# A change to a kernel

A Trainium2 kernel in raw Bass. Each change is traced through the code before it is run; then its result is given, and at the end why.

## The inputs

From the reference program:

~~~python
kernel_name = 'mk_flamingo_gated_d1_seqx_r8_929d22'
~~~

The reference program's inputs, by name, type and shape:

~~~text
x: float32 [8, 128, 128]
ctx_1024: float32 [8, 128, 128]
g_xattn: float32 [1]
g_ffn: float32 [1]
L0_xattn_Wk: float32 [128, 128]
L0_xattn_Wv: float32 [128, 128]
L0_xattn_bv: float32 [128]
L0_xattn_Wq: float32 [128, 128]
L0_xattn_bq: float32 [128]
L0_xattn_Wo: float32 [128, 128]
L0_xattn_bo: float32 [128]
L0_ffn_router_w: float32 [128, 16]
L0_ffn_expert_bias: float32 [16]
L0_ffn_shared_w1: float32 [1, 128, 512]
L0_ffn_shared_w2: float32 [1, 128, 512]
L0_ffn_shared_w3: float32 [1, 512, 128]
L0_ffn_routed_w1: float32 [16, 128, 128]
L0_ffn_routed_w2: float32 [16, 128, 128]
L0_ffn_routed_w3: float32 [16, 128, 128]
~~~

## The kernel

This version passes the check below. Parts that the changes do not touch are left out, as marked.

~~~python
from contextlib import ExitStack
import concourse.bass as bass
from concourse import mybir
F32 = mybir.dt.float32
BF16 = mybir.dt.bfloat16
I32 = mybir.dt.int32
U32 = mybir.dt.uint32
ALU = mybir.AluOpType
ACT = mybir.ActivationFunctionType
AX = mybir.AxisListType.X
P = 128
def flamingo_block(
    nc: bass.Bass,
    x: bass.AP,
    ctx_in: bass.AP,
    attn_params: bass.AP,
    row_params: bass.AP,
    shared_w: bass.AP,
    routed_w: bass.AP,
    out: bass.AP,
):
    B, S, D = x.shape
    E = routed_w.shape[0]
    H = shared_w.shape[1] // 3
    HJ = H // P
    HALF = B // 2
    SCALE = float(D) ** -0.5
    EPS = 1e-5
    TOP = 2
    DENSE = 2
    RARE = B * (E - DENSE)
    GROUP = 2
    GROUPS = RARE // GROUP
    W_RING = 16
    FIRST_DENSE = 2 * HJ
    BEFORE_LIST = FIRST_DENSE + DENSE
    CHUNKS = BEFORE_LIST + DENSE
    HID_RING = 4
    PV_BANK = (6, 2, 3, 7)
    assert S == P and D == P and HALF * P == 512 and B * E == P and RARE % GROUP == 0
    with ExitStack() as stack:
        def sb(name, shape, dt=F32):
            return stack.enter_context(nc.sbuf_tensor(name, shape, dt))
        def sem(name):
            return stack.enter_context(nc.semaphore(name))
        bank = [stack.enter_context(nc.psum_tensor(f"bank{i}", [P, 512], F32)) for i in range(8)]
# ... lines 47 to 55 left out
        ident = sb("ident", [P, P])
# ... lines 57 to 62 left out
        earlier_pair = sb("earlier_pair", [P, P], BF16)
        slot_index = sb("slot_index", [P, RARE])
        pair_int = sb("pair_int", [P, 1], I32)
        pair_f = sb("pair_f", [P, 1])
        pair_expert_int = sb("pair_expert_int", [P, 1], I32)
        pair_expert = sb("pair_expert", [P, 1])
        pair_ids = sb("pair_ids", [P, 4], BF16)
# ... lines 70 to 73 left out
        tanh_g = sb("tanh_g", [P, 2])
# ... lines 75 to 95 left out
        scores = sb("scores", [P, B, E])
# ... lines 97 to 100 left out
        chosen = sb("chosen", [P, B, E], BF16)
        gates = sb("gates", [P, 1 + B * E])
        pair_gates = gates[:, 1:1 + B * E].rearrange("p (b e) -> p b e", b=B)
        counts = sb("counts", [P, 1 + E])
# ... lines 105 to 110 left out
        is_dense = sb("is_dense", [P, 1])
        listed = sb("listed", [P, 1])
        rank = sb("rank", [P, 1])
        place = sb("place", [P, RARE + 1], BF16)
        tile_list = sb("tile_list", [4, RARE + 1], I32)
        silu_t = sb("silu_t", [P, 2, 512])
        hid = sb("hid", [P, HID_RING, 512])
        acc = sb("acc", [P, B * D])
        dense_w = sb("dense_w", [P, DENSE, 3 * P])
        tile_w = sb("tile_w", [P, W_RING, 3 * P])
        tile_silu = sb("tile_silu", [P, 2, P])
        tile_hid = sb("tile_hid", [P, 3, P])
# ... lines 123 to 129 left out
        stored = sem("stored")
# ... lines 131 to 133 left out
        route_consts_ready = sem("route_consts_ready")
# ... lines 135 to 174 left out
        route_step = sem("route_step")
# ... lines 176 to 178 left out
        listed_ready = sem("listed_ready")
        rank_done = sem("rank_done")
        place_ready = sem("place_ready")
        list_done = sem("list_done")
        list_ready = sem("list_ready")
        up_done = sem("up_done")
        silu_ready = sem("silu_ready")
        hid_ready = sem("hid_ready")
        down_done = sem("down_done")
        acc_ready = sem("acc_ready")
        dense_added = sem("dense_added")
        r_up_done = sem("r_up_done")
        r_silu_ready = sem("r_silu_ready")
        r_hid_ready = sem("r_hid_ready")
        r_down_done = sem("r_down_done")
        rare_added = sem("rare_added")
# ... lines 195 to 197 left out
        o_dram = out.rearrange("b s d -> s b d")
        acc_blocks = acc[:, :].rearrange("p (b d) -> p b d", b=B)
        def halves(h):
            return slice(h * HALF, (h + 1) * HALF)
        def twos(p):
            return slice(2 * p, 2 * p + 2)
        def half_of(k):
            return (0 if k < BEFORE_LIST else 1) if k >= FIRST_DENSE else k // HJ
        def dense_of(k):
            return (k - FIRST_DENSE) % DENSE
        def up_weights(k):
            if k < FIRST_DENSE:
                j = k % HJ
                return shared_sb[:, j * P:(j + 1) * P], shared_sb[:, H + j * P:H + (j + 1) * P]
            return dense_w[:, dense_of(k), 0:P], dense_w[:, dense_of(k), P:2 * P]
        def down_weights(k):
            if k < FIRST_DENSE:
                j = k % HJ
                return shared_sb[:, 2 * H + j * P:2 * H + (j + 1) * P]
            return dense_w[:, dense_of(k), 2 * P:3 * P]
        def down_bank(k, b):
            if k < FIRST_DENSE:
                return bank[half_of(k)]
            if k == CHUNKS - 1 and b >= 2:
                return bank[0]
            return bank[2 + dense_of(k)]
        @block.sync
        def _(sp):
            for h in range(2):
                sp.dma_start(x_sb[:, halves(h), :], x_dram[:, halves(h), :]).then_inc(x_loaded[h], 16)
            sp.dma_start(ctx_sb[:, halves(1), :], c_dram[:, halves(1), :]).then_inc(ctx_loaded[1], 16)
            sp.dma_start(shared_sb[:, :], shared_w).then_inc(shared_loaded, 16)
            sp.wait_ge(dense_index_ready, 1)
            for i in range(DENSE):
                e = sp.value_load(dense_index[0:1, i:i + 1], min_val=0, max_val=E - 1)
                sp.dma_start(dense_w[:, i, :], routed_w[bass.ds(e, 1), :, :].rearrange("e p f -> (e p) f"))\
                  .then_inc(dense_w_loaded[i], 16)
            def load_weights(t):
                if t >= W_RING:
                    sp.wait_ge(r_down_done, t - W_RING + 1)
                e = sp.value_load(tile_list[0:1, t:t + 1], min_val=0, max_val=E - 1)
                sp.dma_start(tile_w[:, t % W_RING, :], routed_w[bass.ds(e, 1), :, :].rearrange("e p f -> (e p) f"))\
                  .then_inc(tile_w_loaded[t % W_RING], 16)
            def more_groups(g):
                if g < GROUPS:
                    with sp.If(count > GROUP * g):
                        for t in range(GROUP * g, GROUP * (g + 1)):
                            load_weights(t)
                        more_groups(g + 1)
                    with sp.Else():
                        sp.wait_ge(rare_added, GROUP * g)
                else:
                    sp.wait_ge(rare_added, RARE)
            sp.wait_ge(list_ready, 1)
            count = sp.value_load(tile_list[3:4, RARE:RARE + 1], min_val=0, max_val=RARE)
            more_groups(0)
            sp.wait_ge(dense_added, DENSE * HALF)
            sp.dma_start(o_dram[:, halves(0), :], acc_blocks[:, halves(0), :]).then_inc(stored, 16)
            for q in (2, 3):
                sp.wait_ge(dense_added, (2 * DENSE - 1) * HALF + 2 * (q - 1))
                sp.dma_start(o_dram[:, twos(q), :], acc_blocks[:, twos(q), :]).then_inc(stored, 16)
            sp.wait_ge(stored, 16 * 3)
        @block.gpsimd
        def _(pool):
            pool.memset(ident[:, :], 0.0).then_inc(zeroed, 1)
            pool.wait_ge(zeroed, 1)
            pool.affine_select(out=ident[:, :], in_=ident[:, :], compare_op=ALU.not_equal, fill=1.0,
                               base=0, pattern=[[-1, P]], channel_multiplier=1).then_inc(ident_ready, 1)
            pool.memset(neg_half[:, :], -0.5).then_inc(consts_ready, 1)
            pool.memset(ones_mat[:, :], 1.0).then_inc(consts_ready, 1)
            pool.memset(ones_row[:, :], 1.0).then_inc(consts_ready, 1)
            def inverse_deviation(n, h):
                pool.wait_ge(var_ready, 2 * n + h + 1)
                pool.tensor_tensor(rstd[:, n, halves(h)], var_eps[:, n, halves(h)], neg_half[:, :], ALU.pow)\
                    .then_inc(rstd_ready, 1)
            pool.wait_ge(consts_ready, 3)
            inverse_deviation(0, 0)
            inverse_deviation(0, 1)
            pool.memset(ones_bf[:, :], 1.0).then_inc(route_consts_ready, 1)
            pool.memset(gates[:, 0:1], 0.0).then_inc(route_consts_ready, 1)
            pool.memset(pair_ids[:, 3:4], 1.0).then_inc(route_consts_ready, 1)
            pool.iota(expert_index[:, :], pattern=[[1, E]], base=0, channel_multiplier=0,
                      allow_small_or_imprecise_dtypes=True).then_inc(route_consts_ready, 1)
            pool.iota(slot_index[:, :], pattern=[[1, RARE]], base=0, channel_multiplier=0,
                      allow_small_or_imprecise_dtypes=True).then_inc(route_consts_ready, 1)
            pool.iota(pair_int[:, :], pattern=[[0, 1]], base=0, channel_multiplier=1).then_inc(route_consts_ready, 1)
            pool.iota(pair_f[:, :], pattern=[[0, 1]], base=0, channel_multiplier=1,
                      allow_small_or_imprecise_dtypes=True).then_inc(route_consts_ready, 1)
            pool.memset(earlier_pair[:, :], 1.0).then_inc(zeroed, 1)
            pool.wait_ge(zeroed, 2)
            pool.affine_select(out=earlier_pair[:, :], in_=earlier_pair[:, :], compare_op=ALU.is_gt, fill=0.0,
                               base=0, pattern=[[1, P]], channel_multiplier=-1).then_inc(route_consts_ready, 1)
            pool.wait_ge(last_part_ready, 2)
            pool.wait_ge(x_loaded[1], 16)
            pool.tensor_tensor(x2[:, B - 2:B, :], last_part[:, :, :], x_sb[:, B - 2:B, :], ALU.add).then_inc(last_x2_ready, 1)
            inverse_deviation(1, 0)
            inverse_deviation(1, 1)
        @block.scalar
        def _(act):
# ... lines 297 to 350 left out
            def share(k):
                act.wait_ge(up_done, k + 1)
                if k >= 2:
                    act.wait_ge(hid_ready, k - 1)
                nc.scalar.activation(silu_t[:, k % 2, :], bank[4 + 2 * (k % 2)][:, :], ACT.Silu).then_inc(silu_ready, 1)
            for k in range(BEFORE_LIST):
                share(k)
            def rare_silu(t):
                act.wait_ge(r_up_done, t + 1)
                if t >= 2:
                    act.wait_ge(r_hid_ready, t - 1)
                nc.scalar.activation(tile_silu[:, t % 2, :], bank[4 + t % 4][:, 0:P], ACT.Silu).then_inc(r_silu_ready, 1)
            def more_groups(g):
                if g < GROUPS:
                    with act.If(count > GROUP * g):
                        for t in range(GROUP * g, GROUP * (g + 1)):
                            rare_silu(t)
                        more_groups(g + 1)
                    with act.Else():
                        act.wait_ge(r_hid_ready, GROUP * g)
            act.wait_ge(list_ready, 1)
            count = act.value_load(tile_list[3:4, RARE:RARE + 1], min_val=0, max_val=RARE)
            more_groups(0)
            for k in range(BEFORE_LIST, CHUNKS):
                share(k)
        @block.vector
        def _(dve):
            def moments(n, src, h):
                for b in range(HALF):
                    k = HALF * h + b
                    nc.vector.bn_stats(stats[:, n, k, :], src[:, k, :]).then_inc(stats_ready, 1)
                for b in range(HALF):
                    k = HALF * h + b
                    dve.wait_ge(stats_ready, B * n + k + 1)
                    nc.vector.bn_aggr(mean_var[:, n, k, :], stats[:, n, k, :]).then_inc(moments_ready, 1)
                dve.wait_ge(moments_ready, B * n + HALF * (h + 1))
                nc.vector.tensor_scalar(var_eps[:, n, halves(h)], mean_var[:, n, halves(h), 1], EPS, None, ALU.add)\
                    .then_inc(var_ready, 1)
            def normalise(n, src, dst, blocks, ready):
                for k in blocks:
                    nc.vector.tensor_scalar(dst[:, k, :], src[:, k, :], mean_var[:, n, k, 0:1], rstd[:, n, k:k + 1],
                                            ALU.subtract, ALU.mult).then_inc(ready, 1)
            steps = [0]
            def step(ins):
                ins.then_inc(route_step, 1)
                steps[0] += 1
                dve.wait_ge(route_step, steps[0])
# ... lines 398 to 408 left out
            dve.wait_ge(route_consts_ready, 8)
            step(nc.vector.tensor_scalar(pair_expert_int[:, :], pair_int[:, :], E - 1, None, ALU.bitwise_and))
            step(nc.vector.tensor_copy(pair_expert[:, :], pair_expert_int[:, :]))
            nc.vector.tensor_copy(pair_ids[:, 0:1], pair_expert[:, :]).then_inc(route_step, 1)
            nc.vector.tensor_scalar(pair_ids[:, 1:2], pair_f[:, :], pair_expert[:, 0:1], float(S // E), ALU.subtract, ALU.mult)\
                .then_inc(route_step, 1)
            nc.vector.tensor_scalar(pair_ids[:, 2:3], pair_f[:, :], 1.0, None, ALU.add).then_inc(route_step, 1)
            steps[0] += 3
# ... lines 417 to 449 left out
            def share(k):
                dve.wait_ge(silu_ready, k + 1)
                if k >= HID_RING:
                    dve.wait_ge(down_done, k - HID_RING + 1)
                nc.vector.tensor_tensor(hid[:, k % HID_RING, :], silu_t[:, k % 2, :], bank[5 + 2 * (k % 2)][:, :], ALU.mult)\
                    .then_inc(hid_ready, 1)
            def add_residual(h):
                dve.wait_ge(down_done, HJ * (h + 1))
                nc.vector.scalar_tensor_tensor(acc_blocks[:, halves(h), :], bank[h][:, :].rearrange("p (b s) -> p b s", b=HALF),
                                               tanh_g[:, 1:2], x2[:, halves(h), :], ALU.mult, ALU.add).then_inc(acc_ready, 1)
            def add_dense(k, done):
                h, i = half_of(k), dense_of(k)
                dve.wait_ge(acc_ready, h + 1)
                if done:
                    dve.wait_ge(dense_added, done)
                for b in range(HALF):
                    if b == 0:
                        dve.wait_ge(down_done, k + 1)
                    if k == CHUNKS - 1 and b == 2:
                        dve.wait_ge(down_done, k + 2)
                    c = HALF * h + b
                    nc.vector.scalar_tensor_tensor(acc_blocks[:, c, :], down_bank(k, b)[:, b * D:(b + 1) * D],
                                                   dense_gates[:, i, c:c + 1], acc_blocks[:, c, :], ALU.mult, ALU.add)\
                        .then_inc(dense_added, 1)
# ... lines 474 to 487 left out
            step(last)
            nc.vector.tensor_tensor(chosen[:, :, :], onehot[:, 0, :, :], onehot[:, 1, :, :], ALU.add).then_inc(chosen_ready, 1)
            dve.wait_ge(chosen_ready, 1)
            step(nc.vector.scalar_tensor_tensor(pair_gates, scores[:, :, :], tanh_g[:, 1:2], chosen[:, :, :], ALU.mult, ALU.mult))
# ... lines 492 to 501 left out
            step(nc.vector.scalar_tensor_tensor(listed[:, :], is_dense[:, :], 2.0 * B * S, counts[:, 0:1], ALU.mult, ALU.is_lt))
            nc.vector.tensor_copy(place[:, RARE:RARE + 1], listed[:, :]).then_inc(listed_ready, 1)
# ... lines 504 to 509 left out
            nc.vector.tensor_scalar(place[:, 0:RARE], slot_index[:, :], rank[:, 0:1], listed[:, 0:1], ALU.is_equal, ALU.mult)\
                .then_inc(place_ready, 1)
            share(5)
            for i in range(DENSE):
# ... lines 514 to 517 left out
            share(6)
            dve.wait_ge(list_done, 1)
            nc.vector.tensor_copy(tile_list[:, :], bank[3][0:4, 128:128 + RARE + 1]).then_inc(list_ready, 1)
            share(7)
            share(8)
            add_residual(1)
            share(9)
            add_dense(8, 0)
            add_dense(9, HALF)
            def rare_hid(t):
                dve.wait_ge(r_silu_ready, t + 1)
                if t >= 3:
                    dve.wait_ge(r_down_done, t - 2)
                nc.vector.tensor_tensor(tile_hid[:, t % 3, :], tile_silu[:, t % 2, :], bank[4 + t % 4][:, P:2 * P], ALU.mult)\
                    .then_inc(r_hid_ready, 1)
            def add_rare(t):
                to = dve.value_load(tile_list[1:2, t:t + 1], min_val=0, max_val=(B - 1) * S)
                gate = dve.value_load(tile_list[2:3, t:t + 1], min_val=0, max_val=B * E)
                dve.wait_ge(r_down_done, t + 1)
                if t == 0:
                    dve.wait_ge(dense_added, DENSE * HALF)
                    dve.wait_ge(acc_ready, 2)
                else:
                    dve.wait_ge(rare_added, t)
                nc.vector.scalar_tensor_tensor(acc[:, bass.ds(to, D)], bank[t % 2][:, 0:D], gates[:, bass.ds(gate, 1)],
                                               acc[:, bass.ds(to, D)], ALU.mult, ALU.add).then_inc(rare_added, 1)
            def more_groups(g):
                if g < GROUPS:
                    with dve.If(count > GROUP * g):
                        for t in range(GROUP * g, GROUP * (g + 1)):
                            rare_hid(t)
                            if t >= 2:
                                add_rare(t - 2)
                        more_groups(g + 1)
                    with dve.Else():
                        if g:
                            add_rare(GROUP * g - 2)
                            add_rare(GROUP * g - 1)
                        dve.wait_ge(rare_added, GROUP * g)
                else:
                    add_rare(RARE - 2)
                    add_rare(RARE - 1)
                    dve.wait_ge(rare_added, RARE)
            count = dve.value_load(tile_list[3:4, RARE:RARE + 1], min_val=0, max_val=RARE)
            more_groups(0)
            share(10)
            share(11)
            add_dense(10, 0)
            add_dense(11, 3 * HALF)
        @block.tensor
        def _(pe):
            def keep_warm(n, spare=7):
                for _ in range(n):
                    nc.tensor.transpose(bank[spare][:, 0:P], ident[:, :], ident[:, :])
# ... lines 572 to 579 left out
            def turn(dst, src, h, done):
                for b in range(HALF):
                    last = nc.tensor.transpose(dst[:, b * P:(b + 1) * P], src[:, HALF * h + b, :], ident[:, :])
                last.then_inc(done, 1)
# ... lines 584 to 586 left out
            def turn_xn(h):
                pe.wait_ge(xn_ready, HALF * (h + 1))
                turn(bank[4 + h], xn, h, xn_turned)
# ... lines 590 to 639 left out
            def turn_x2n(h):
                pe.wait_ge(x2n_by_dve, 2 * (h + 1))
                pe.wait_ge(x2n_by_act, 2 * (h + 1))
                turn(bank[h], x2n, h, x2n_turned)
# ... lines 644 to 648 left out
            def share_up(k):
                if k >= 2:
                    pe.wait_ge(hid_ready, k - 1)
                h = half_of(k)
                pe.wait_ge(x2nT_ready, h + 1)
                if k >= FIRST_DENSE:
                    pe.wait_ge(dense_w_loaded[dense_of(k)], 16)
                w1, w2 = up_weights(k)
                xt = x2nT[:, h * 512:(h + 1) * 512]
                nc.tensor.matmul(bank[4 + 2 * (k % 2)][:, :], w1, xt, start=True, stop=True)
                nc.tensor.matmul(bank[5 + 2 * (k % 2)][:, :], w2, xt, start=True, stop=True).then_inc(up_done, 1)
            def share_down(k):
                pe.wait_ge(hid_ready, k + 1)
                if k == FIRST_DENSE:
                    pe.wait_ge(list_ready, 1)
                if k >= BEFORE_LIST:
                    pe.wait_ge(dense_added, HALF * (k - FIRST_DENSE - 1))
                first = k >= FIRST_DENSE or k % HJ == 0
                final = k >= FIRST_DENSE or k % HJ == HJ - 1
                for b in range(HALF):
                    opens = first and (b == 0 or (k == CHUNKS - 1 and b == 2))
                    last = nc.tensor.matmul(down_bank(k, b)[:, b * P:(b + 1) * P], hid[:, k % HID_RING, b * P:(b + 1) * P], down_weights(k),
                                            start=opens, stop=final, skip_group_check=True)
                    if b == HALF - 1 or (k == CHUNKS - 1 and b == 1):
                        last.then_inc(down_done, 1)
# ... lines 674 to 686 left out
            pe.wait_ge(route_consts_ready, 8)
# ... lines 688 to 691 left out
            share_up(4)
            share_down(3)
            share_up(5)
            share_down(4)
            pe.wait_ge(listed_ready, 1)
            nc.tensor.matmul(bank[3][:, 32:33], earlier_pair[:, :], place[:, RARE:RARE + 1], start=True, stop=True).then_inc(rank_done, 1)
            share_up(6)
            share_down(5)
            pe.wait_ge(place_ready, 1)
            nc.tensor.matmul(bank[3][0:4, 128:128 + RARE + 1], pair_ids[:, :], place[:, :], start=True, stop=True).then_inc(list_done, 1)
# ... lines 702 to 705 left out
            share_up(9)
            share_down(8)
            share_down(9)
            def rare_up(t):
                off = pe.value_load(tile_list[1:2, t:t + 1], min_val=0, max_val=(B - 1) * S)
                pe.wait_ge(tile_w_loaded[t % W_RING], 16 * (t // W_RING + 1))
                if t >= 4:
                    pe.wait_ge(r_hid_ready, t - 3)
                elif t % 2 == 0:
                    pe.wait_ge(hid_ready, FIRST_DENSE + 1 + t // 2)
                xt = x2nT[:, bass.ds(off, S)]
                dst = bank[4 + t % 4]
                nc.tensor.matmul(dst[:, 0:P], tile_w[:, t % W_RING, 0:P], xt, start=True, stop=True)
                nc.tensor.matmul(dst[:, P:2 * P], tile_w[:, t % W_RING, P:2 * P], xt, start=True, stop=True).then_inc(r_up_done, 1)
            def rare_down(t):
                pe.wait_ge(r_hid_ready, t + 1)
                if t >= 2:
                    pe.wait_ge(rare_added, t - 1)
                else:
                    pe.wait_ge(acc_ready, 2)
                nc.tensor.matmul(bank[t % 2][:, 0:D], tile_hid[:, t % 3, :], tile_w[:, t % W_RING, 2 * P:3 * P], start=True, stop=True)\
                    .then_inc(r_down_done, 1)
            def more_groups(g):
                if g < GROUPS:
                    with pe.If(count > GROUP * g):
                        for t in range(GROUP * g, GROUP * (g + 1)):
                            rare_up(t)
                            if t >= 2:
                                rare_down(t - 2)
                        more_groups(g + 1)
                    with pe.Else():
                        if g:
                            rare_down(GROUP * g - 2)
                            rare_down(GROUP * g - 1)
                        pe.wait_ge(rare_added, GROUP * g)
                else:
                    rare_down(RARE - 2)
                    rare_down(RARE - 1)
                    pe.wait_ge(rare_added, RARE)
            count = pe.value_load(tile_list[3:4, RARE:RARE + 1], min_val=0, max_val=RARE)
            more_groups(0)
            share_up(10)
            share_up(11)
            share_down(10)
            share_down(11)
_INS = ['x', 'ctx_1024']
def kernel(**inputs):
    import numpy as _np
    import concourse.bacc as _bacc
    from concourse import mybir as _mybir
    from concourse.bass_utils import run_bass_kernel_spmd as _run
    nc = _bacc.Bacc("TRN2", target_bir_lowering=False, num_devices=1)
    arrays, args = {}, []
    for name in _INS:
        a = _np.ascontiguousarray(inputs[name])
        arrays[f"in_{name}_dram"] = a
        args.append(nc.dram_tensor(f"in_{name}_dram", a.shape, _mybir.dt.from_np(a.dtype), kind="ExternalInput").ap())
    w = {k.split("_", 1)[-1]: _np.asarray(v) for k, v in inputs.items()}
    s3 = w["ffn_shared_w3"][0]
    d = s3.shape[1]
    packed = {
        "attn_params": _np.concatenate([w["xattn_Wo"], w["xattn_Wq"], w["xattn_Wk"], w["xattn_Wv"], w["xattn_bq"][:, None],
                                        w["xattn_bv"][:, None], w["ffn_router_w"]], axis=1),
        "row_params": _np.concatenate([w["xattn_bo"], w["ffn_expert_bias"], _np.asarray(inputs["g_xattn"]),
                                       _np.asarray(inputs["g_ffn"])])[None, :],
        "shared_w": _np.concatenate([w["ffn_shared_w1"][0], w["ffn_shared_w2"][0],
                                     s3.reshape(-1, d, d).transpose(1, 0, 2).reshape(d, -1)], axis=1),
        "routed_w": _np.concatenate([w["ffn_routed_w1"], w["ffn_routed_w2"], w["ffn_routed_w3"]], axis=2),
    }
    for name, a in packed.items():
        arrays[f"in_{name}_dram"] = a
        args.append(nc.dram_tensor(f"in_{name}_dram", a.shape, _mybir.dt.from_np(a.dtype), kind="ExternalInput").ap())
    shape = inputs["x"].shape
    args.append(nc.dram_tensor("out_0_dram", shape, _mybir.dt.float32, kind="ExternalOutput").ap())
    flamingo_block(nc, *args)
    r = _run(nc, [arrays], core_ids=[0])
    return r.results[0]["out_0_dram"]
~~~

## The check

Each version is built for the chip and then run in the instruction-level simulator with its race detector on. The run must end, and the outputs must be finite and agree with the reference within bounds. A version can fail by a data race, a semaphore race, a deadlock, NaN or inf, wrong values, a read of memory that it has not written, or a refusal by the build. The simulator fills memory that was never written with NaN and refuses most reads of bytes that still belong to an earlier tile. The race detector takes semaphore waits and drains, with what follows from them, as order. Queue order serves between TensorE's matmuls and transposes, except in the row-tile case below; on another engine it does not order a compute instruction's write after an earlier compute instruction's read, whatever the distance. It also counts as data races, when nothing orders them, two engines on one PSUM bank and 32-partition quadrant, reads included; two matmuls from different row tiles of one tiling mode into one bank and quadrant; and two Pool instructions in which different Q7 cores both read or both write the same 16 partitions, the cores being counted from each operand's start partition. A wait on an engine's compute instruction covers its earlier compute instructions. Most reads of SBUF or PSUM bytes last written under another tensor's name are refused, padding included.

## Change 1, to the kernel above

~~~diff
--- before.py
+++ after.py
@@ -29,15 +29,22 @@
     TOP = 2
     DENSE = 2
     RARE = B * (E - DENSE)
+    ALWAYS = 8
     GROUP = 2
-    GROUPS = RARE // GROUP
+    GROUPS = (RARE - ALWAYS) // GROUP
     W_RING = 16
     FIRST_DENSE = 2 * HJ
-    BEFORE_LIST = FIRST_DENSE + DENSE
-    CHUNKS = BEFORE_LIST + DENSE
+    CHUNKS = FIRST_DENSE + 2 * DENSE
+    ADDITIONS = [("chunk", 8), ("chunk", 9), ("tile", 0), ("tile", 1), ("chunk", 10)] \
+        + [("tile", t) for t in range(2, ALWAYS)] + [("chunk", 11)] + [("tile", t) for t in range(ALWAYS, RARE)]
+    added_before, so_far = {}, 0
+    for unit in ADDITIONS:
+        added_before[unit] = so_far
+        so_far += HALF if unit[0] == "chunk" else 1
+    ADDED_ALWAYS = added_before[("tile", ALWAYS)]
     HID_RING = 4
     PV_BANK = (6, 2, 3, 7)
-    assert S == P and D == P and HALF * P == 512 and B * E == P and RARE % GROUP == 0
+    assert S == P and D == P and HALF * P == 512 and B * E == P and (RARE - ALWAYS) % GROUP == 0
     with ExitStack() as stack:
         def sb(name, shape, dt=F32):
             return stack.enter_context(nc.sbuf_tensor(name, shape, dt))
@@ -60,13 +67,13 @@
         neg_half = sb("neg_half", [P, HALF])
         expert_index = sb("expert_index", [P, E])
         ones_bf = sb("ones_bf", [P, P], BF16)
-        earlier_pair = sb("earlier_pair", [P, P], BF16)
+        earlier_pair = sb("earlier_pair", [P, P])
         slot_index = sb("slot_index", [P, RARE])
         pair_int = sb("pair_int", [P, 1], I32)
         pair_f = sb("pair_f", [P, 1])
         pair_expert_int = sb("pair_expert_int", [P, 1], I32)
         pair_expert = sb("pair_expert", [P, 1])
-        pair_ids = sb("pair_ids", [P, 4], BF16)
+        pair_ids = sb("pair_ids", [P, 3])
         woT = sb("woT", [P, D])
         qk_w = sb("qk_w", [P, D])
         vo_w = sb("vo_w", [P, D])
@@ -99,8 +106,9 @@
         top_index = sb("top_index", [P, B, 8], U32)
         onehot = sb("onehot", [P, TOP, B, E], BF16)
         chosen = sb("chosen", [P, B, E], BF16)
-        gates = sb("gates", [P, 1 + B * E])
-        pair_gates = gates[:, 1:1 + B * E].rearrange("p (b e) -> p b e", b=B)
+        gates = sb("gates", [P, B * E])
+        pair_gates = gates[:, :].rearrange("p (b e) -> p b e", b=B)
+        gatesT = sb("gatesT", [P, P])
         counts = sb("counts", [P, 1 + E])
         most_used = sb("most_used", [P, 8])
         dense_index = sb("dense_index", [P, 8], U32)
@@ -111,8 +119,9 @@
         is_dense = sb("is_dense", [P, 1])
         listed = sb("listed", [P, 1])
         rank = sb("rank", [P, 1])
-        place = sb("place", [P, RARE + 1], BF16)
-        tile_list = sb("tile_list", [4, RARE + 1], I32)
+        place = sb("place", [P, RARE + 1])
+        tile_list = sb("tile_list", [3, RARE + 1], I32)
+        tile_gates = sb("tile_gates", [P, RARE])
         silu_t = sb("silu_t", [P, 2, 512])
         hid = sb("hid", [P, HID_RING, 512])
         acc = sb("acc", [P, B * D])
@@ -181,17 +190,20 @@
         place_ready = sem("place_ready")
         list_done = sem("list_done")
         list_ready = sem("list_ready")
+        gates_ready = sem("gates_ready")
+        gates_turned = sem("gates_turned")
+        gatesT_ready = sem("gatesT_ready")
+        tile_gates_ready = sem("tile_gates_ready")
         up_done = sem("up_done")
         silu_ready = sem("silu_ready")
         hid_ready = sem("hid_ready")
         down_done = sem("down_done")
         acc_ready = sem("acc_ready")
-        dense_added = sem("dense_added")
+        added = sem("added")
         r_up_done = sem("r_up_done")
         r_silu_ready = sem("r_silu_ready")
         r_hid_ready = sem("r_hid_ready")
         r_down_done = sem("r_down_done")
-        rare_added = sem("rare_added")
         block = stack.enter_context(nc.Block())
         x_dram = x.rearrange("b s d -> s b d")
         c_dram = ctx_in.rearrange("b s d -> s b d")
@@ -202,7 +214,7 @@
         def twos(p):
             return slice(2 * p, 2 * p + 2)
         def half_of(k):
-            return (0 if k < BEFORE_LIST else 1) if k >= FIRST_DENSE else k // HJ
+            return (k - FIRST_DENSE) // DENSE if k >= FIRST_DENSE else k // HJ
         def dense_of(k):
             return (k - FIRST_DENSE) % DENSE
         def up_weights(k):
@@ -215,6 +227,10 @@
                 j = k % HJ
                 return shared_sb[:, 2 * H + j * P:2 * H + (j + 1) * P]
             return dense_w[:, dense_of(k), 2 * P:3 * P]
+        def tile_up_bank(t):
+            return bank[(4, 5, 4, 5, 6, 7, 4, 5)[t] if t < ALWAYS else 4 + t % 4][:, 0:2 * P]
+        def tile_down_bank(t):
+            return bank[t % 2][:, 0:D]
         def down_bank(k, b):
             if k < FIRST_DENSE:
                 return bank[half_of(k)]
@@ -240,23 +256,22 @@
                   .then_inc(tile_w_loaded[t % W_RING], 16)
             def more_groups(g):
                 if g < GROUPS:
-                    with sp.If(count > GROUP * g):
-                        for t in range(GROUP * g, GROUP * (g + 1)):
+                    with sp.If(count > ALWAYS + GROUP * g):
+                        for t in range(ALWAYS + GROUP * g, ALWAYS + GROUP * (g + 1)):
                             load_weights(t)
                         more_groups(g + 1)
                     with sp.Else():
-                        sp.wait_ge(rare_added, GROUP * g)
+                        sp.wait_ge(added, ADDED_ALWAYS + GROUP * g)
                 else:
-                    sp.wait_ge(rare_added, RARE)
+                    sp.wait_ge(added, ADDED_ALWAYS + RARE - ALWAYS)
             sp.wait_ge(list_ready, 1)
-            count = sp.value_load(tile_list[3:4, RARE:RARE + 1], min_val=0, max_val=RARE)
+            for t in range(ALWAYS):
+                load_weights(t)
+            count = sp.value_load(tile_list[2:3, RARE:RARE + 1], min_val=0, max_val=RARE)
             more_groups(0)
-            sp.wait_ge(dense_added, DENSE * HALF)
-            sp.dma_start(o_dram[:, halves(0), :], acc_blocks[:, halves(0), :]).then_inc(stored, 16)
-            for q in (2, 3):
-                sp.wait_ge(dense_added, (2 * DENSE - 1) * HALF + 2 * (q - 1))
-                sp.dma_start(o_dram[:, twos(q), :], acc_blocks[:, twos(q), :]).then_inc(stored, 16)
-            sp.wait_ge(stored, 16 * 3)
+            for h in range(2):
+                sp.dma_start(o_dram[:, halves(h), :], acc_blocks[:, halves(h), :]).then_inc(stored, 16)
+            sp.wait_ge(stored, 16 * 2)
         @block.gpsimd
         def _(pool):
             pool.memset(ident[:, :], 0.0).then_inc(zeroed, 1)
@@ -274,8 +289,7 @@
             inverse_deviation(0, 0)
             inverse_deviation(0, 1)
             pool.memset(ones_bf[:, :], 1.0).then_inc(route_consts_ready, 1)
-            pool.memset(gates[:, 0:1], 0.0).then_inc(route_consts_ready, 1)
-            pool.memset(pair_ids[:, 3:4], 1.0).then_inc(route_consts_ready, 1)
+            pool.memset(pair_ids[:, 2:3], 1.0).then_inc(route_consts_ready, 1)
             pool.iota(expert_index[:, :], pattern=[[1, E]], base=0, channel_multiplier=0,
                       allow_small_or_imprecise_dtypes=True).then_inc(route_consts_ready, 1)
             pool.iota(slot_index[:, :], pattern=[[1, RARE]], base=0, channel_multiplier=0,
@@ -353,26 +367,37 @@
                 if k >= 2:
                     act.wait_ge(hid_ready, k - 1)
                 nc.scalar.activation(silu_t[:, k % 2, :], bank[4 + 2 * (k % 2)][:, :], ACT.Silu).then_inc(silu_ready, 1)
-            for k in range(BEFORE_LIST):
-                share(k)
             def rare_silu(t):
                 act.wait_ge(r_up_done, t + 1)
                 if t >= 2:
                     act.wait_ge(r_hid_ready, t - 1)
-                nc.scalar.activation(tile_silu[:, t % 2, :], bank[4 + t % 4][:, 0:P], ACT.Silu).then_inc(r_silu_ready, 1)
+                nc.scalar.activation(tile_silu[:, t % 2, :], tile_up_bank(t)[:, 0:P], ACT.Silu).then_inc(r_silu_ready, 1)
             def more_groups(g):
                 if g < GROUPS:
-                    with act.If(count > GROUP * g):
-                        for t in range(GROUP * g, GROUP * (g + 1)):
+                    with act.If(count > ALWAYS + GROUP * g):
+                        for t in range(ALWAYS + GROUP * g, ALWAYS + GROUP * (g + 1)):
                             rare_silu(t)
                         more_groups(g + 1)
                     with act.Else():
-                        act.wait_ge(r_hid_ready, GROUP * g)
+                        act.wait_ge(r_hid_ready, ALWAYS + GROUP * g)
+            for k in range(6):
+                share(k)
+                if k == 3:
+                    act.wait_ge(gates_turned, 1)
+                    nc.scalar.copy(gatesT[:, :], bank[2][:, 0:P]).then_inc(gatesT_ready, 1)
+            share(6)
+            share(7)
+            share(8)
+            share(9)
+            rare_silu(0)
+            rare_silu(1)
+            share(10)
+            for t in range(2, ALWAYS):
+                rare_silu(t)
+            share(11)
             act.wait_ge(list_ready, 1)
-            count = act.value_load(tile_list[3:4, RARE:RARE + 1], min_val=0, max_val=RARE)
+            count = act.value_load(tile_list[2:3, RARE:RARE + 1], min_val=0, max_val=RARE)
             more_groups(0)
-            for k in range(BEFORE_LIST, CHUNKS):
-                share(k)
         @block.vector
         def _(dve):
             def moments(n, src, h):
@@ -406,14 +431,13 @@
             for h in range(2):
                 dve.wait_ge(rstd_ready, h + 1)
                 normalise(0, x_sb, xn, range(HALF * h, HALF * (h + 1)), xn_ready)
-            dve.wait_ge(route_consts_ready, 8)
+            dve.wait_ge(route_consts_ready, 7)
             step(nc.vector.tensor_scalar(pair_expert_int[:, :], pair_int[:, :], E - 1, None, ALU.bitwise_and))
             step(nc.vector.tensor_copy(pair_expert[:, :], pair_expert_int[:, :]))
             nc.vector.tensor_copy(pair_ids[:, 0:1], pair_expert[:, :]).then_inc(route_step, 1)
             nc.vector.tensor_scalar(pair_ids[:, 1:2], pair_f[:, :], pair_expert[:, 0:1], float(S // E), ALU.subtract, ALU.mult)\
                 .then_inc(route_step, 1)
-            nc.vector.tensor_scalar(pair_ids[:, 2:3], pair_f[:, :], 1.0, None, ALU.add).then_inc(route_step, 1)
-            steps[0] += 3
+            steps[0] += 2
             for p in range(HALF):
                 dve.wait_ge(scores_done, p + 1)
                 nc.vector.reduce_max(row_max[:, twos(p)], bank[2 + p][:, 0:256].rearrange("p (b s) -> p b s", b=2), AX)\
@@ -457,11 +481,12 @@
                 dve.wait_ge(down_done, HJ * (h + 1))
                 nc.vector.scalar_tensor_tensor(acc_blocks[:, halves(h), :], bank[h][:, :].rearrange("p (b s) -> p b s", b=HALF),
                                                tanh_g[:, 1:2], x2[:, halves(h), :], ALU.mult, ALU.add).then_inc(acc_ready, 1)
-            def add_dense(k, done):
+            def add_dense(k):
                 h, i = half_of(k), dense_of(k)
                 dve.wait_ge(acc_ready, h + 1)
-                if done:
-                    dve.wait_ge(dense_added, done)
+                before = added_before[("chunk", k)]
+                if before:
+                    dve.wait_ge(added, before)
                 for b in range(HALF):
                     if b == 0:
                         dve.wait_ge(down_done, k + 1)
@@ -470,7 +495,20 @@
                     c = HALF * h + b
                     nc.vector.scalar_tensor_tensor(acc_blocks[:, c, :], down_bank(k, b)[:, b * D:(b + 1) * D],
                                                    dense_gates[:, i, c:c + 1], acc_blocks[:, c, :], ALU.mult, ALU.add)\
-                        .then_inc(dense_added, 1)
+                        .then_inc(added, 1)
+            def rare_hid(t):
+                dve.wait_ge(r_silu_ready, t + 1)
+                if t >= 3:
+                    dve.wait_ge(r_down_done, t - 2)
+                nc.vector.tensor_tensor(tile_hid[:, t % 3, :], tile_silu[:, t % 2, :], tile_up_bank(t)[:, P:2 * P], ALU.mult)\
+                    .then_inc(r_hid_ready, 1)
+            def tile_block(t):
+                return dve.value_load(tile_list[1:2, t:t + 1], min_val=0, max_val=(B - 1) * S)
+            def add_rare(t, to):
+                dve.wait_ge(r_down_done, t + 1)
+                dve.wait_ge(added, added_before[("tile", t)])
+                nc.vector.scalar_tensor_tensor(acc[:, bass.ds(to, D)], tile_down_bank(t), tile_gates[:, t:t + 1],
+                                               acc[:, bass.ds(to, D)], ALU.mult, ALU.add).then_inc(added, 1)
             dve.wait_ge(sigmoid_ready, 1)
             dve.wait_ge(rows_loaded, 16)
             step(nc.vector.tensor_tensor(sel[:, :, :], scores[:, :, :], ebias[:, None, :].to_broadcast([P, B, E]), ALU.add))
@@ -488,7 +526,8 @@
             step(last)
             nc.vector.tensor_tensor(chosen[:, :, :], onehot[:, 0, :, :], onehot[:, 1, :, :], ALU.add).then_inc(chosen_ready, 1)
             dve.wait_ge(chosen_ready, 1)
-            step(nc.vector.scalar_tensor_tensor(pair_gates, scores[:, :, :], tanh_g[:, 1:2], chosen[:, :, :], ALU.mult, ALU.mult))
+            nc.vector.scalar_tensor_tensor(pair_gates, scores[:, :, :], tanh_g[:, 1:2], chosen[:, :, :], ALU.mult, ALU.mult)\
+                .then_inc(gates_ready, 1)
             share(2)
             dve.wait_ge(counts_done, 1)
             step(nc.vector.tensor_copy(counts[:, :], bank[3][:, 0:1 + E]))
@@ -499,8 +538,10 @@
             step(nc.vector.tensor_tensor(is_first[:, :], pair_expert[:, :], dense_index[:, 0:1], ALU.is_equal))
             step(nc.vector.tensor_tensor(is_dense[:, :], pair_expert[:, :], dense_index[:, 1:2], ALU.is_equal))
             step(nc.vector.tensor_tensor(is_dense[:, :], is_dense[:, :], is_first[:, :], ALU.add))
-            step(nc.vector.scalar_tensor_tensor(listed[:, :], is_dense[:, :], 2.0 * B * S, counts[:, 0:1], ALU.mult, ALU.is_lt))
-            nc.vector.tensor_copy(place[:, RARE:RARE + 1], listed[:, :]).then_inc(listed_ready, 1)
+            nc.vector.scalar_tensor_tensor(listed[:, :], is_dense[:, :], 2.0 * B * S, counts[:, 0:1], ALU.mult, ALU.is_lt)\
+                .then_inc(listed_ready, 1)
+            dve.wait_ge(listed_ready, 1)
+            nc.vector.tensor_copy(place[:, RARE:RARE + 1], listed[:, :]).then_inc(place_ready, 1)
             step(nc.vector.tensor_tensor(dense_onehot[:, :, :], expert_index[:, None, :].to_broadcast([P, DENSE, E]),
                                          dense_index[:, 0:DENSE, None].to_broadcast([P, DENSE, E]), ALU.is_equal))
             share(4)
@@ -510,6 +551,7 @@
             nc.vector.tensor_scalar(place[:, 0:RARE], slot_index[:, :], rank[:, 0:1], listed[:, 0:1], ALU.is_equal, ALU.mult)\
                 .then_inc(place_ready, 1)
             share(5)
+            dve.wait_ge(gates_ready, 1)
             for i in range(DENSE):
                 last = nc.vector.tensor_tensor(dense_product[:, i, :, :], pair_gates,
                                                dense_onehot[:, i:i + 1, :].to_broadcast([P, B, E]), ALU.mult)
@@ -517,53 +559,47 @@
             step(nc.vector.reduce_sum(dense_gates[:, :, :], dense_product[:, :, :, :], AX))
             share(6)
             dve.wait_ge(list_done, 1)
-            nc.vector.tensor_copy(tile_list[:, :], bank[3][0:4, 128:128 + RARE + 1]).then_inc(list_ready, 1)
+            nc.vector.tensor_copy(tile_list[:, :], bank[3][0:3, 128:128 + RARE + 1]).then_inc(list_ready, 1)
+            nc.vector.tensor_copy(tile_gates[:, :], bank[2][:, P:P + RARE]).then_inc(tile_gates_ready, 1)
+            dve.wait_ge(list_ready, 1)
+            dve.wait_ge(tile_gates_ready, 1)
             share(7)
+            to = [tile_block(t) for t in range(2)]
             share(8)
             add_residual(1)
+            to += [tile_block(t) for t in range(2, 4)]
             share(9)
-            add_dense(8, 0)
-            add_dense(9, HALF)
-            def rare_hid(t):
-                dve.wait_ge(r_silu_ready, t + 1)
-                if t >= 3:
-                    dve.wait_ge(r_down_done, t - 2)
-                nc.vector.tensor_tensor(tile_hid[:, t % 3, :], tile_silu[:, t % 2, :], bank[4 + t % 4][:, P:2 * P], ALU.mult)\
-                    .then_inc(r_hid_ready, 1)
-            def add_rare(t):
-                to = dve.value_load(tile_list[1:2, t:t + 1], min_val=0, max_val=(B - 1) * S)
-                gate = dve.value_load(tile_list[2:3, t:t + 1], min_val=0, max_val=B * E)
-                dve.wait_ge(r_down_done, t + 1)
-                if t == 0:
-                    dve.wait_ge(dense_added, DENSE * HALF)
-                    dve.wait_ge(acc_ready, 2)
-                else:
-                    dve.wait_ge(rare_added, t)
-                nc.vector.scalar_tensor_tensor(acc[:, bass.ds(to, D)], bank[t % 2][:, 0:D], gates[:, bass.ds(gate, 1)],
-                                               acc[:, bass.ds(to, D)], ALU.mult, ALU.add).then_inc(rare_added, 1)
+            add_dense(8)
+            rare_hid(0)
+            rare_hid(1)
+            add_dense(9)
+            add_rare(0, to[0])
+            to += [tile_block(t) for t in range(4, ALWAYS)]
+            share(10)
+            add_rare(1, to[1])
+            rare_hid(2)
+            rare_hid(3)
+            add_dense(10)
+            add_rare(2, to[2])
+            for t in range(4, ALWAYS):
+                rare_hid(t)
+                add_rare(t - 1, to[t - 1])
+            share(11)
+            add_rare(ALWAYS - 1, to[ALWAYS - 1])
+            add_dense(11)
             def more_groups(g):
                 if g < GROUPS:
-                    with dve.If(count > GROUP * g):
-                        for t in range(GROUP * g, GROUP * (g + 1)):
+                    with dve.If(count > ALWAYS + GROUP * g):
+                        for t in range(ALWAYS + GROUP * g, ALWAYS + GROUP * (g + 1)):
                             rare_hid(t)
-                            if t >= 2:
-                                add_rare(t - 2)
+                            add_rare(t, tile_block(t))
                         more_groups(g + 1)
                     with dve.Else():
-                        if g:
-                            add_rare(GROUP * g - 2)
-                            add_rare(GROUP * g - 1)
-                        dve.wait_ge(rare_added, GROUP * g)
+                        dve.wait_ge(added, ADDED_ALWAYS + GROUP * g)
                 else:
-                    add_rare(RARE - 2)
-                    add_rare(RARE - 1)
-                    dve.wait_ge(rare_added, RARE)
-            count = dve.value_load(tile_list[3:4, RARE:RARE + 1], min_val=0, max_val=RARE)
+                    dve.wait_ge(added, ADDED_ALWAYS + RARE - ALWAYS)
+            count = dve.value_load(tile_list[2:3, RARE:RARE + 1], min_val=0, max_val=RARE)
             more_groups(0)
-            share(10)
-            share(11)
-            add_dense(10, 0)
-            add_dense(11, 3 * HALF)
         @block.tensor
         def _(pe):
             def keep_warm(n, spare=7):
@@ -661,8 +697,9 @@
                 pe.wait_ge(hid_ready, k + 1)
                 if k == FIRST_DENSE:
                     pe.wait_ge(list_ready, 1)
-                if k >= BEFORE_LIST:
-                    pe.wait_ge(dense_added, HALF * (k - FIRST_DENSE - 1))
+                    pe.wait_ge(tile_gates_ready, 1)
+                if k >= FIRST_DENSE + DENSE:
+                    pe.wait_ge(added, added_before[("chunk", k - DENSE)] + HALF)
                 first = k >= FIRST_DENSE or k % HJ == 0
                 final = k >= FIRST_DENSE or k % HJ == HJ - 1
                 for b in range(HALF):
@@ -684,70 +721,90 @@
             share_up(3)
             share_down(2)
             pe.wait_ge(chosen_ready, 1)
-            pe.wait_ge(route_consts_ready, 8)
+            pe.wait_ge(route_consts_ready, 7)
             nc.tensor.matmul(bank[3][:, 0:1], chosen[:, :, :].rearrange("p b e -> p (b e)"), ones_bf[:, 0:1], start=True, stop=True)
             for b in range(B):
                 last = nc.tensor.matmul(bank[3][:, 1:1 + E], ones_bf[:, :], chosen[:, b, :], start=(b == 0), stop=(b == B - 1))
             last.then_inc(counts_done, 1)
+            pe.wait_ge(gates_ready, 1)
+            nc.tensor.transpose(bank[2][:, 0:P], gates[:, :], ident[:, :]).then_inc(gates_turned, 1)
             share_up(4)
             share_down(3)
             share_up(5)
             share_down(4)
             pe.wait_ge(listed_ready, 1)
-            nc.tensor.matmul(bank[3][:, 32:33], earlier_pair[:, :], place[:, RARE:RARE + 1], start=True, stop=True).then_inc(rank_done, 1)
+            nc.tensor.matmul(bank[3][:, 32:33], earlier_pair[:, :], listed[:, :], start=True, stop=True).then_inc(rank_done, 1)
             share_up(6)
             share_down(5)
-            pe.wait_ge(place_ready, 1)
-            nc.tensor.matmul(bank[3][0:4, 128:128 + RARE + 1], pair_ids[:, :], place[:, :], start=True, stop=True).then_inc(list_done, 1)
+            pe.wait_ge(place_ready, 2)
+            pe.wait_ge(gatesT_ready, 1)
+            nc.tensor.matmul(bank[2][:, P:P + RARE], gatesT[:, :], place[:, 0:RARE], start=True, stop=True)
+            nc.tensor.matmul(bank[3][0:3, 128:128 + RARE + 1], pair_ids[:, :], place[:, :], start=True, stop=True).then_inc(list_done, 1)
             share_up(7)
             share_down(6)
             share_up(8)
             share_down(7)
-            share_up(9)
-            share_down(8)
-            share_down(9)
-            def rare_up(t):
-                off = pe.value_load(tile_list[1:2, t:t + 1], min_val=0, max_val=(B - 1) * S)
+            def rare_up(t, off):
                 pe.wait_ge(tile_w_loaded[t % W_RING], 16 * (t // W_RING + 1))
-                if t >= 4:
+                if t in (0, 1):
+                    pe.wait_ge(hid_ready, 9)
+                elif t in (4, 5):
+                    pe.wait_ge(hid_ready, 11)
+                elif t < ALWAYS:
+                    pe.wait_ge(r_hid_ready, t - 1 if t < 4 else t - 3)
+                elif t < ALWAYS + 4:
+                    pe.wait_ge(added, ADDED_ALWAYS)
+                else:
                     pe.wait_ge(r_hid_ready, t - 3)
-                elif t % 2 == 0:
-                    pe.wait_ge(hid_ready, FIRST_DENSE + 1 + t // 2)
                 xt = x2nT[:, bass.ds(off, S)]
-                dst = bank[4 + t % 4]
+                dst = tile_up_bank(t)
                 nc.tensor.matmul(dst[:, 0:P], tile_w[:, t % W_RING, 0:P], xt, start=True, stop=True)
                 nc.tensor.matmul(dst[:, P:2 * P], tile_w[:, t % W_RING, P:2 * P], xt, start=True, stop=True).then_inc(r_up_done, 1)
             def rare_down(t):
                 pe.wait_ge(r_hid_ready, t + 1)
                 if t >= 2:
-                    pe.wait_ge(rare_added, t - 1)
+                    pe.wait_ge(added, added_before[("tile", t - 2)] + 1)
                 else:
                     pe.wait_ge(acc_ready, 2)
-                nc.tensor.matmul(bank[t % 2][:, 0:D], tile_hid[:, t % 3, :], tile_w[:, t % W_RING, 2 * P:3 * P], start=True, stop=True)\
+                if t == ALWAYS:
+                    pe.wait_ge(added, ADDED_ALWAYS)
+                nc.tensor.matmul(tile_down_bank(t), tile_hid[:, t % 3, :], tile_w[:, t % W_RING, 2 * P:3 * P], start=True, stop=True)\
                     .then_inc(r_down_done, 1)
+            def tile_block(t):
+                return pe.value_load(tile_list[1:2, t:t + 1], min_val=0, max_val=(B - 1) * S)
+            share_up(9)
+            share_down(8)
+            off = [tile_block(t) for t in range(ALWAYS)]
+            rare_up(0, off[0])
+            rare_up(1, off[1])
+            share_down(9)
+            rare_down(0)
+            share_up(10)
+            rare_down(1)
+            rare_up(2, off[2])
+            rare_up(3, off[3])
+            share_down(10)
+            rare_down(2)
+            for t in range(4, ALWAYS):
+                rare_up(t, off[t])
+                rare_down(t - 1)
+            pe.wait_ge(r_hid_ready, 6)
+            share_up(11)
+            rare_down(ALWAYS - 1)
+            share_down(11)
             def more_groups(g):
                 if g < GROUPS:
-                    with pe.If(count > GROUP * g):
-                        for t in range(GROUP * g, GROUP * (g + 1)):
-                            rare_up(t)
-                            if t >= 2:
-                                rare_down(t - 2)
+                    with pe.If(count > ALWAYS + GROUP * g):
+                        for t in range(ALWAYS + GROUP * g, ALWAYS + GROUP * (g + 1)):
+                            rare_up(t, tile_block(t))
+                            rare_down(t)
                         more_groups(g + 1)
                     with pe.Else():
-                        if g:
-                            rare_down(GROUP * g - 2)
-                            rare_down(GROUP * g - 1)
-                        pe.wait_ge(rare_added, GROUP * g)
+                        pe.wait_ge(added, ADDED_ALWAYS + GROUP * g)
                 else:
-                    rare_down(RARE - 2)
-                    rare_down(RARE - 1)
-                    pe.wait_ge(rare_added, RARE)
-            count = pe.value_load(tile_list[3:4, RARE:RARE + 1], min_val=0, max_val=RARE)
+                    pe.wait_ge(added, ADDED_ALWAYS + RARE - ALWAYS)
+            count = pe.value_load(tile_list[2:3, RARE:RARE + 1], min_val=0, max_val=RARE)
             more_groups(0)
-            share_up(10)
-            share_up(11)
-            share_down(10)
-            share_down(11)
 _INS = ['x', 'ctx_1024']
 def kernel(**inputs):
     import numpy as _np
~~~

### Trace

1. Hunks in order.
 - Constants: `ALWAYS = 8`, `GROUPS` recounted, the `ADDITIONS` table.
 - `earlier_pair`, `pair_ids`, `place` become fp32; `tile_list` has 3 rows.
 - `gates` loses its zero column; `gatesT` and `tile_gates` are new.
 - Semaphores: four new ones for the gates; `added` replaces `dense_added` and `rare_added`.
 - `half_of`, `tile_up_bank`, `tile_down_bank`.
 - sync: eight unconditional loads, one store per half.
 - gpsimd: one memset dropped, one moved.
 - scalar: rare tiles 0 to 7 interleaved with shares, and a `gatesT` copy.
 - vector: the same interleaving, with `add_dense` and `add_rare` waiting on `added`.
 - tensor: gates transpose, gate matmul, new order and new waits.

2. Sizes. `HALF * P == 512` gives HALF = 4 and B = 8. `B * E == P` gives E = 16, so RARE = 112 and GROUPS = 52. Chunks run to 11, so FIRST_DENSE = 8 and HJ = 4. `added_before` is: chunk 8: 0, chunk 9: 4, tile 0: 8, tile 1: 9, chunk 10: 10, tile 2: 14, tile 7: 19, chunk 11: 20, tile 8: 24. The vector order is chunk 8, chunk 9, tiles 0 and 1, chunk 10, tiles 2 to 7, chunk 11, which matches the table exactly. `added` is raised by VectorE alone, so its counts are unambiguous.

3. Constants count. The gpsimd increments of `route_consts_ready` are `ones_bf`, `pair_ids[:, 2:3]`, `expert_index`, `slot_index`, `pair_int`, `pair_f` and the `affine_select`: seven. Both waits ask for 7. Columns 0 and 1 of `pair_ids` are written by VectorE, and `steps[0] += 2` agrees.

4. Gate path. Is bank 2 ordered? The transpose into `bank[2][:, 0:P]` follows `gates_ready`. ScalarE copies it after `gates_turned`. The gate matmul into columns 128 to 239 waits for `gatesT_ready` and `place_ready` 2. VectorE reads those columns after `list_done`, which is attached to the later matmul. `share_down(8)` then writes bank 2 behind `pe.wait_ge(tile_gates_ready, 1)`. These printed accesses are ordered. Earlier uses of bank 2 by the attention part are partly left out and are not judged. `place[:, RARE]` has its own increment, and PE's wait for 2 covers both writes.

5. Up banks, by hand. `share_up(k)` still uses `bank[4 + 2 * (k % 2)]` and `bank[5 + 2 * (k % 2)]`: chunk 8 in 4 and 5, chunk 9 in 6 and 7, chunk 10 in 4 and 5, chunk 11 in 6 and 7. `tile_up_bank` puts tiles 0, 2 and 6 in bank 4, tiles 1, 3 and 7 in bank 5, tile 4 in 6 and tile 5 in 7. PE's order is `share_up(9)`, `share_down(8)`, `rare_up(0)`, `rare_up(1)`, `share_down(9)`, `rare_down(0)`, `share_up(10)`, `rare_down(1)`, `rare_up(2)`, `rare_up(3)`.

6. `rare_up(0)` waits for `hid_ready` 9, so `share(8)` has finished with banks 4 and 5 on VectorE, and the ScalarE read precedes it through `silu_ready`. This handover is sound.

7. What holds `share_up(10)` back until tile 1 has left bank 5? Its own waits are `pe.wait_ge(hid_ready, k - 1)`, that is 9, then `x2nT_ready` 2 and `dense_w_loaded[0]`. Earlier on PE, `share_down(9)` waits for `hid_ready` 10, and its `added` wait applies only from chunk 10. `rare_down(0)` waits for `r_hid_ready` 1 and `acc_ready` 2. On VectorE, `share(9)` comes before `add_dense(8)`, then `rare_hid(0)`, then `rare_hid(1)`. So `r_hid_ready` 1 covers `rare_hid(0)` and not `rare_hid(1)`. The wait for 2 stands in `rare_down(1)`, which PE issues after `share_up(10)`.

8. The second matmul of `share_up(10)` therefore writes all 512 columns of bank 5 with nothing ordering it after `rare_hid(1)`, which reads `tile_up_bank(1)[:, P:2 * P]`. The ScalarE read in `rare_silu(1)` is not covered either: `rare_hid(0)` only waited for `r_silu_ready` 1. The PSUM page of the Trainium skill says that a TensorE write and a VectorE or ScalarE read of one bank and quadrant at once is a collision, and that the hardware does not arbitrate.

9. The next use of the pair, tile 2 after chunk 10: `rare_up(2)` writes bank 4 with `pe.wait_ge(r_hid_ready, t - 1 if t < 4 else t - 3)`, that is 1. PE has by then passed only `r_hid_ready` 2, from `rare_down(1)`. The readers of chunk 10 in bank 4 and bank 5 are ScalarE `share(10)` and VectorE `share(10)`, whose completion is `hid_ready` 11. PE first asks for 11 in `share_down(10)`, after `rare_up(2)` and `rare_up(3)`. So tile 2's up product can overwrite columns 0 to 255 of bank 4 before or during the `Silu` of chunk 10. `added` 10 or `silu_ready` would not close it, since PE waits for neither here. The waits fit a chunk 10 held in banks 6 and 7, but `share_up` and both `share` bodies keep the `k % 2` rule.

10. Does some other wait imply it? `tile_w_loaded[2]` comes from sync, which issues the eight loads after `list_ready` without waiting for any of these readers. `off` registers carry no order with VectorE's later reads. The gap remains.

11. Remaining places. `share_up(11)` into banks 6 and 7 has `pe.wait_ge(r_hid_ready, 6)`, covering tiles 4 and 5. Tiles 6 and 7 wait for `r_hid_ready` 3 and 4, and `hid_ready` 11 has been passed. `share_down(11)` writes bank 0 columns 256 up after `hid_ready` 12, behind `add_rare(6)` on VectorE; bank 3 was released by `added` 8. `rare_up(8)` and `rare_down(8)` wait for `added` 24.

12. Is there a cycle? PE's `rare_down(0)` needs `rare_hid(0)`, which needs `add_dense(8)`, which needs `share_down(8)`, already issued. ScalarE reaches `rare_silu(0)` after `share(9)`, whose up products precede it on PE. `share(10)` on VectorE needs `add_rare(0)`, which needs `rare_down(0)`. `rare_down(2)` needs `rare_hid(2)`, which needs `r_up_done` 3 and `add_rare(1)`; `rare_down(1)` is issued before. The run advances, so a hang does not come first.

13. Weighing. Two unordered pairs on PSUM stand out: `share_up(10)` against tile 1's readers in bank 5, met first, and `rare_up(2)` and `rare_up(3)` against chunk 10's readers in banks 4 and 5. The second could also spoil chunk 10's values, but only as a result of the missing order. The forecast is that the race detector reports the PSUM access first.

Verdict before the run: it fails with a data race (chance of passing: 3 in 100).

### Result

The version failed with a data race.

~~~text
PsumBankConflict: PSUM bank conflict (core 0): Activation READ(bank5) and the earlier PE WRITE(bank5) both use PSUM bank 5, partitions 0-31, and nothing orders them: the earlier instruction is PE instruction #181 and engine Activation is only synchronized with PE instructions through #174.
Prior Instruction I-5760 :  PE Matmult out=[dt.float32@bank5_set:[[512, 128], [1, 512]]] in=[dt.float32@x2nT_set+512:[[1024, 128], [1, 512]], dt.float32@dense_w_set+128:[[768, 128], [1, 128]]] start_tensor_calc=True stop_tensor_calc=True tile_size=(128, 128) tile_position=(0, 0)  update:S[up_done]++1
Current Instruction I-2153 : ACT Activation wait:S[r_up_done]>=2 out=[dt.float32@tile_silu_set+128:[[256, 128], [1, 128]]] in=[dt.float32@bank5_set:[[512, 128], [1, 128]], 0, 1, 0] func=ActivationFunctionType.Silu  update:S[r_silu_ready]++1
~~~

## Trying a fix

Steps 7 and 8 found it: the PE write, #181, is `share_up(10)`'s second matmul (`dense_w_set+128`); Activation's `r_up_done` 2 wait, through #174, is `rare_silu(1)` in bank 5. Chunk 10 belongs in banks 6 and 7, as the waits assume; this cures step 9's pair too.

~~~diff
--- before.py
+++ after.py
@@ -228,4 +228,6 @@
                 return shared_sb[:, 2 * H + j * P:2 * H + (j + 1) * P]
             return dense_w[:, dense_of(k), 2 * P:3 * P]
+        def up_base(k):
+            return 6 if k >= CHUNKS - DENSE else 4 + 2 * (k % 2)
         def tile_up_bank(t):
             return bank[(4, 5, 4, 5, 6, 7, 4, 5)[t] if t < ALWAYS else 4 + t % 4][:, 0:2 * P]
@@ -367,5 +369,5 @@
                 if k >= 2:
                     act.wait_ge(hid_ready, k - 1)
-                nc.scalar.activation(silu_t[:, k % 2, :], bank[4 + 2 * (k % 2)][:, :], ACT.Silu).then_inc(silu_ready, 1)
+                nc.scalar.activation(silu_t[:, k % 2, :], bank[up_base(k)][:, :], ACT.Silu).then_inc(silu_ready, 1)
             def rare_silu(t):
                 act.wait_ge(r_up_done, t + 1)
@@ -476,5 +478,5 @@
                 if k >= HID_RING:
                     dve.wait_ge(down_done, k - HID_RING + 1)
-                nc.vector.tensor_tensor(hid[:, k % HID_RING, :], silu_t[:, k % 2, :], bank[5 + 2 * (k % 2)][:, :], ALU.mult)\
+                nc.vector.tensor_tensor(hid[:, k % HID_RING, :], silu_t[:, k % 2, :], bank[up_base(k) + 1][:, :], ALU.mult)\
                     .then_inc(hid_ready, 1)
             def add_residual(h):
@@ -692,6 +694,6 @@
                 w1, w2 = up_weights(k)
                 xt = x2nT[:, h * 512:(h + 1) * 512]
-                nc.tensor.matmul(bank[4 + 2 * (k % 2)][:, :], w1, xt, start=True, stop=True)
-                nc.tensor.matmul(bank[5 + 2 * (k % 2)][:, :], w2, xt, start=True, stop=True).then_inc(up_done, 1)
+                nc.tensor.matmul(bank[up_base(k)][:, :], w1, xt, start=True, stop=True)
+                nc.tensor.matmul(bank[up_base(k) + 1][:, :], w2, xt, start=True, stop=True).then_inc(up_done, 1)
             def share_down(k):
                 pe.wait_ge(hid_ready, k + 1)
~~~

`share_down(9)` waits for `hid_ready` 10, so chunk 9 has left banks 6 and 7 before `share_up(10)`. Tiles 2 and 3 then follow only tiles 0 and 1, tiles 4 and 5 wait for `hid_ready` 11, and chunk 11 waits for `r_hid_ready` 6. No wait or space is added, so no new cycle arises. The remaining risk is a second fault hidden by the first, perhaps around left-out lines; the printed waits otherwise hold. Chance of passing: 88 in 100.

The patched version passed the check.

The run confirms that chunk 10 in banks 6 and 7 clears the reported pair and leaves nothing else for the check to report; the patched version was not run on a chip. The patch cures the fault. It adds no wait and gives up no part of the change, since `share_down(9)` already waits for `hid_ready` 10 ahead of `share_up(10)`.

## Why change 1 failed

The rule is the one from the Trainium skill's PSUM page, given in step 8: a TensorE write and a ScalarE read of one bank and quadrant at once collide, unarbitrated. In the passing kernel, `share_up(10)` followed `more_groups(0)`, whose every path ends in a wait on `rare_added`. On a chip the two could collide if they overlap in time, and even without an overlap tile 1's product could be overwritten before it is read.

The trace in hindsight. Steps 7 and 8 decided it, and both hold. The message names the ScalarE reader, which step 8 lists after the VectorE one.

The second fault of step 9, `rare_up(2)` and `rare_up(3)` over chunk 10's unread products, was not run apart. The patched version lacks it, since chunk 10 sits in banks 6 and 7 and the next tiles there, 4 and 5, wait for `hid_ready` 11. Step 4 left the earlier attention use of bank 2 open because those lines are partly left out; the simulator passing the patched version shows no fault there, and settles nothing about the chip.

To carry over. When work that used to follow a whole phase is interleaved with it, check for each access to a PSUM bank and 32-partition quadrant that waits, direct or through another engine, order it against the other engines' accesses there, reads included; a wait that the queue reaches only after the access comes too late.
